# A change to a kernel

A Trainium2 kernel in raw Bass. Each change is traced through the code before it is run; then its result is given, and at the end why.

## The inputs

From the reference program:

~~~python
kernel_name = 'mk_adj_preln_d2_adj_r2_33d497'
_drawn_inputs = setup_inputs
def setup_inputs(seed: int=0):
    np.random.seed(seed)
    _w = jnp.asarray
    def _rec_inputs():
        import jax
        import jax.numpy as jnp
        _gk = jax.random.key(seed)
        x = -0.0005207 + 1.001 * jax.random.normal(jax.random.fold_in(_gk, 1), (8192, 128), jnp.float32)
        _a = jax.random.bernoulli(jax.random.fold_in(_gk, 2), 0.000244141, (8192, 8192))
        _a = jnp.logical_or(_a, jnp.swapaxes(_a, -1, -2))
        _a = jnp.logical_or(_a, jnp.eye(8192, dtype=bool))
        _af = _a.astype(jnp.float32)
        _af = _af * jax.random.uniform(jax.random.fold_in(_gk, 3), (8192, 8192), jnp.float32, 0.05, 1)
        adj = _af
        return (x, adj)
    x, adj = _rec_inputs()
    def _L0_gnn_setup():
        import jax, jax.numpy as jnp
        import numpy as np
        N = 8192
        F_IN = 128
        F_OUT = 128
        key = jax.random.key(seed)
        k1, k2, k3, k4 = jax.random.split(key, 4)
        x = jax.random.normal(k1, (N, F_IN), dtype=jnp.float32)
        adj = jax.random.uniform(k2, (N, N), dtype=jnp.float32)
        bound = 1.0 / np.sqrt(2 * F_IN)
        W = jax.random.uniform(k3, (F_OUT, 2 * F_IN), minval=-bound, maxval=bound, dtype=jnp.float32)
        b = jax.random.uniform(k4, (F_OUT,), minval=-bound, maxval=bound, dtype=jnp.float32)
        return {'x': x, 'adj': adj, 'W': W, 'b': b}
    _L0_gnn_all = _L0_gnn_setup()
    _L0_gnn_in = {k: v for k, v in _L0_gnn_all.items() if k in ('W', 'b')}
    del _L0_gnn_all
    def _L1_gnn_setup():
        import jax, jax.numpy as jnp
        import numpy as np
        N = 4096
        D = 128
        key = jax.random.key(seed)
        kx, ka, kw1, kw2 = jax.random.split(key, 4)
        x = jax.random.normal(kx, (N, D), dtype=jnp.float32)
        A = jax.random.uniform(ka, (N, N), dtype=jnp.float32)
        s = 0.05
        W1 = jax.random.normal(kw1, (D, D), dtype=jnp.float32) * s
        b1 = jnp.zeros((D,), dtype=jnp.float32)
        W2 = jax.random.normal(kw2, (D, D), dtype=jnp.float32) * s
        b2 = jnp.zeros((D,), dtype=jnp.float32)
        return {'x': x, 'A': A, 'W1': W1, 'b1': b1, 'W2': W2, 'b2': b2}
    _L1_gnn_all = _L1_gnn_setup()
    _L1_gnn_in = {k: v for k, v in _L1_gnn_all.items() if k in ('W1', 'b1', 'W2', 'b2')}
    del _L1_gnn_all
    return {'x': x, 'adj': adj, 'L0_gnn_W': _L0_gnn_in['W'], 'L0_gnn_b': _L0_gnn_in['b'], 'L1_gnn_W1': _L1_gnn_in['W1'], 'L1_gnn_b1': _L1_gnn_in['b1'], 'L1_gnn_W2': _L1_gnn_in['W2'], 'L1_gnn_b2': _L1_gnn_in['b2']}
def setup_inputs(seed=0):
    import zlib
    import numpy as np
    out = dict(_drawn_inputs(seed))
    spreads = {'L1_gnn_b1': (0.0, 0.1), 'L1_gnn_b2': (0.0, 0.1)}
    factors = {}
    for name, (base, spread) in spreads.items():
        noise = np.random.default_rng([zlib.crc32(name.encode()), seed]).standard_normal(out[name].shape)
        drawn = base * np.exp(spread * noise) if base else spread * noise
        out[name] = jnp.asarray(drawn.astype(out[name].dtype))
    for name, factor in factors.items():
        out[name] = (out[name] * factor).astype(out[name].dtype)
    return out
~~~

## The kernel

This version passes the check below.

~~~python
from collections import namedtuple
from contextlib import ExitStack
import concourse.bass as bass
from concourse import mybir
F32 = mybir.dt.float32
F32R = mybir.dt.float32r
BF16 = mybir.dt.bfloat16
ALU = mybir.AluOpType
ACT = mybir.ActivationFunctionType
P = 128
N = 8192
F = 128
R = 1024
CHUNKS = N // R
BANK = 512
HALVES = R // BANK
SLABS = R // P
PER_TILE = 2
TILES = SLABS // PER_TILE
DEPTH = 4
TILES_OF_ROWS = CHUNKS * TILES
HALF = SLABS // 2
EPS = 1e-5
LEAD_ONLY, SHARED, SIDE_ONLY, EXTRA = "lead", "shared", "side", "extra"
Block = namedtuple("Block", "chunk rows j n kind g_needed extras extra_rows slab")
LEAD = (0, 1, 0)
SIDE = (1, 0)
LATE = 2
EARLY = 2 * CHUNKS + CHUNKS // 2
FETCHED = CHUNKS - 2
def plan():
    chunks = []
    for i in range(CHUNKS):
        lead, side = (i, 0, i, 1, LEAD_ONLY), (i, 0, 0, 1, SHARED)
        if i == 0:
            runs = [(CHUNKS, [lead])]
        elif i <= 2:
            first = 3 if i == 1 else 1
            rest = CHUNKS // 2 + first + 1
            runs = [(first, [lead]), (1, [side]), (rest - i - first, [(i, 0, i + first, 1, LEAD_ONLY)]),
                    (i - 1, [(i, 0, 1, 1, SHARED)]), (CHUNKS - rest, [(i, 0, rest, 1, LEAD_ONLY)])]
        elif i == CHUNKS - 1:
            runs = [(LATE + 1, [(i, 0, i - LATE, 1, LEAD_ONLY), side]),
                    (i - 2 * LATE - 1, [(i, 0, LATE + 1, 1, SHARED)]),
                    (LATE, [(i, 0, i - LATE, 1, SIDE_ONLY)])]
        else:
            pairs = min(CHUNKS - i, i)
            runs = [(pairs, [lead, side]), (CHUNKS - i - pairs, [(i, 0, i + pairs, 1, LEAD_ONLY)]),
                    (i - pairs, [(i, 0, pairs, 1, SHARED)])]
        chunks.append((0, i, runs))
    for i in reversed(range(CHUNKS)):
        n_shared = CHUNKS - 1 - i
        runs = [(1, [(i, 0, i, 1, LEAD_ONLY)]),
                (min(n_shared, 1), [(i, 0, CHUNKS - 1, -1, SHARED)]),
                (n_shared - 1, [(i + 1, 1, i + 1, 0, EXTRA), (i, 0, CHUNKS - 2, -1, SHARED)]),
                (min(n_shared, 1) if i else 0, [(CHUNKS - 1, 0, i + 1, 0, EXTRA)])]
        chunks.append((1, i, runs))
    for i in reversed(range(CHUNKS)):
        last = 1 if i == CHUNKS - 1 else 0
        chunks.append((2, i, [(last + 1, [(i, 0, last, -1, LEAD_ONLY)])]))
    return [(sweep, i, [run for run in runs if run[0] > 0]) for sweep, i, runs in chunks]
def has_side(runs):
    return any(blk[-1] == SHARED for _, blocks in runs for blk in blocks)
def places(blk, sweep):
    if blk.kind == SHARED:
        return 0, 2
    g = LEAD[sweep] if blk.kind == LEAD_ONLY else SIDE[sweep]
    return g, g + 1
def straight_blocks(c):
    return CHUNKS if c == 0 else 2 if c < 2 * CHUNKS else 1
HALF_CHUNK = range(SLABS // 2), range(SLABS // 2, SLABS)
def ln_unit(i):
    return i + 1
def ln1_unit(c):
    return CHUNKS + 1 + c
UNITS = 2 * CHUNKS + 1
def g_count(sweep, j, kind):
    which = sweep + (kind != LEAD_ONLY)
    if which == 0:
        return ln_unit(j) + 1
    if which == 1:
        return ln1_unit(j) + 1
    return UNITS + CHUNKS - j
def build(nc, adj_t, x_rows, consts, out_rows):
    chunks = plan()
    starts = [0]
    for _, _, runs in chunks:
        starts.append(starts[-1] + sum(count * len(blocks) for count, blocks in runs))
    extras_before = [0]
    for _, _, runs in chunks:
        extras_before.append(extras_before[-1] + sum(count for count, blocks in runs for blk in blocks
                                                     if blk[-1] == EXTRA))
    final = len(chunks) - 1
    def ends_with_extra(c):
        return chunks[c][2][-1][1][-1][-1] == EXTRA
    lead_ends = starts[1:]
    lead_ends[CHUNKS - 1] -= LATE
    for c in range(len(chunks)):
        if ends_with_extra(c):
            lead_ends[c] -= 1
    late_slab = SLABS * (lead_ends[CHUNKS - 1] - starts[CHUNKS - 1])
    first_shared = []
    for _, _, runs in chunks:
        kinds = [blk[-1] for count, blocks in runs for _ in range(count) for blk in blocks]
        first_shared.append(kinds.index(SHARED) * SLABS if SHARED in kinds else None)
    freed, n = [None] * CHUNKS, starts[2 * CHUNKS - 1]
    for count, blocks in chunks[2 * CHUNKS - 1][2]:
        for t in range(count):
            for _, _, j0, dj, kind in blocks:
                if kind != EXTRA:
                    freed[j0 + dj * t] = n
                n += 1
    with ExitStack() as ctx:
        def sb(name, shape, dt=F32):
            return ctx.enter_context(nc.sbuf_tensor(name, shape, dt))
        def psum(name, shape):
            return ctx.enter_context(nc.psum_tensor(name, shape, F32))
        def sem(name):
            return ctx.enter_context(nc.semaphore(name))
        x1_dram = nc.dram_tensor("x1_rows", [CHUNKS, P, R], F32, kind="Internal").ap()
        lead_acc = psum("lead_acc", [P, 2, R])
        side_acc = psum("side_acc", [P, R])
        work_ps = psum("work_ps", [P, R])
        h_all = sb("h_all", [P, 2, N])
        part = sb("part", [P, N])
        a_ring = sb("a_ring", [P, TILES, PER_TILE, R])
        a_high = sb("a_high", [P, DEPTH, R], F32R)
        a_rest = sb("a_rest", [P, DEPTH, R], F32R)
        g_high = sb("g_high", [P, 2, SLABS, F], F32R)
        g_rest = sb("g_rest", [P, 2, SLABS, F], F32R)
        x_buf = sb("x_buf", [P, 2, R])
        s_buf = sb("s_buf", [P, R])
        o_buf = sb("o_buf", [P, 2, R])
        x_raw = part
        base = h_all[:, 1]
        stats = sb("stats", [P, SLABS, 6])
        mean_var = sb("mean_var", [P, 2, SLABS, 2])
        dev = sb("dev", [P, 2, SLABS])
        inv = sb("inv", [P, SLABS])
        shift = sb("shift", [P, SLABS])
        consts_sb = sb("consts_sb", [P, 7 * F])
        eps_col = sb("eps_col", [P, 1])
        table_ready = sb("table_ready", [P, 1])
        identity = sb("identity", [P, P])
        consts_loaded = sem("consts_loaded")
        eps_set = sem("eps_set")
        identity_set = sem("identity_set")
        tile_loaded = [sem(f"tile_loaded{v}") for v in range(TILES)]
        high_ready = sem("high_ready")
        g_high_ready = sem("g_high_ready")
        rest_ready = sem("rest_ready")
        slab_used = sem("slab_used")
        half_loaded = [sem(f"half_loaded{q}") for q in range(2)]
        rows_loaded = [sem(f"rows_loaded{i}") for i in range(CHUNKS)]
        x1_stored = [sem(f"x1_stored{p}") for p in range(2)]
        x1_back = [sem(f"x1_back{i}") for i in range(FETCHED)]
        early_loaded = [sem(f"early_loaded{v}") for v in range(TILES)]
        stats_ready = sem("stats_ready")
        var_ready = sem("var_ready")
        dev_ready = sem("dev_ready")
        inv_ready = sem("inv_ready")
        shift_ready = sem("shift_ready")
        h_ready = sem("h_ready")
        turned = sem("turned")
        turned_saved = sem("turned_saved")
        self_product = sem("self_product")
        self_saved = sem("self_saved")
        base_has_x = sem("base_has_x")
        base_ready = sem("base_ready")
        first_x1_has_x = sem("first_x1_has_x")
        sum_ready = sem("sum_ready")
        applied = sem("applied")
        applied_saved = sem("applied_saved")
        first_x1_ready = sem("first_x1_ready")
        side_saved = sem("side_saved")
        extra_saved = sem("extra_saved")
        out_ready = sem("out_ready")
        out_stored = [sem(f"out_stored{p}") for p in range(2)]
        last_out_ready = sem("last_out_ready")
        last_out_stored = sem("last_out_stored")
        block = ctx.enter_context(nc.Block())
        def cols(half):
            return slice(half * BANK, (half + 1) * BANK)
        def weights(q):
            return consts_sb[:, q * F:(q + 1) * F]
        w_self, w_layer = weights(0), [weights(1), weights(2), weights(3)]
        def bias_rows(sweep):
            return weights(4 + sweep).unsqueeze(1).to_broadcast([P, SLABS, F])
        def by_slab(rows):
            return rows.rearrange("p (s f) -> p s f", f=F)
        early_tiles = [h_all[:, 1, (CHUNKS - PER_TILE * (v + 1)) * R:(CHUNKS - PER_TILE * v) * R].rearrange(
            "p (s r) -> p s r", r=R) for v in range(TILES)]
        def slab_of(blk, u):
            tile = early_tiles[u // PER_TILE] if blk.chunk == EARLY else a_ring[:, u // PER_TILE]
            return tile[:, u % PER_TILE]
        def x1_place(c):
            i = chunks[c][1]
            return h_all[:, 0, chunk_cols(i + 2)] if i < FETCHED else x_buf[:, i % 2]
        def last_block(c):
            return SLABS * (starts[c + 1] - starts[c] - 1)
        def chunk_cols(i):
            return slice(i * R, (i + 1) * R)
        def slab_cols(s):
            return slice(s * F, (s + 1) * F)
        def side_chunks(c):
            return sum(1 for _, _, runs in chunks[:c] if has_side(runs))
        def splits_g(c):
            return c <= 2 * CHUNKS
        def run_chunk(eng, c, one_block):
            sweep, _, runs = chunks[c]
            n, extras = starts[c], extras_before[c]
            extra_rows = None
            for count, blocks in runs:
                t = 0
                while t < count and (n - starts[c] < straight_blocks(c) or count - t == 1
                                     or blocks[0][-1] == SIDE_ONLY):
                    for rows, d_rows, j, dj, kind in blocks:
                        rows += d_rows * t
                        one_block(Block(c, rows, j + dj * t, n, kind, g_count(sweep, j, kind) + abs(dj) * t,
                                        extras, extra_rows, (n - starts[c]) * SLABS))
                        n, extras = n + 1, extras + (kind == EXTRA)
                        extra_rows = rows if kind == EXTRA else None
                    t += 1
                if t == count:
                    continue
                per_turn = sum(blk[-1] == EXTRA for blk in blocks)
                with eng.Fori(0, count - t) as k:
                    for q, (rows, d_rows, j0, dj, kind) in enumerate(blocks):
                        if d_rows:
                            rows = k + (rows + t)
                        j = j0 if dj == 0 else k + (j0 + t) if dj > 0 else k * -1 + (j0 - t)
                        needed = g_count(sweep, j0, kind)
                        one_block(Block(c, rows, j, k * len(blocks) + (n + q), kind,
                                        k + (needed + t) if dj else needed,
                                        k + extras if per_turn else extras, extra_rows, None))
                        extras += kind == EXTRA
                        extra_rows = rows if kind == EXTRA else None
                n += (count - t) * len(blocks)
                extras += (count - t - 1) * per_turn
        @block.sync
        def _(sp):
            def load_block(blk):
                if blk.chunk == EARLY:
                    return
                for v in range(TILES):
                    if blk.chunk > 0 or blk.slab > 0:
                        last = 2 if blk.chunk == EARLY + 1 else 1
                        sp.wait_ge(rest_ready, blk.n * SLABS + (PER_TILE * (v + 1) - SLABS * last))
                    sp.dma_start(a_ring[:, v], adj_t[bass.ds(blk.rows * TILES_OF_ROWS + blk.j * TILES + v, 1)].rearrange(
                        "o p s r -> p (o s) r")).then_inc(tile_loaded[v], 16)
            for q in range(2):
                sp.dma_start(x_raw[:, cols(q)], x_rows[0, :, cols(q)]).then_inc(half_loaded[q], 16)
            for c in range(len(chunks)):
                run_chunk(sp, c, load_block)
            for half in range(HALVES):
                sp.wait_ge(last_out_ready, half + 1)
                sp.dma_start(out_rows[chunks[final][1], :, cols(half)], o_buf[:, final % 2, cols(half)]
                             ).then_inc(last_out_stored, 16)
            sp.wait_ge(last_out_stored, 16 * HALVES)
        @block.gpsimd
        def _(pool):
            nc.gpsimd.memset(eps_col[:], EPS).then_inc(eps_set, 1)
            pool.dma_start(x_raw[:, chunk_cols(1)], x_rows[1]).then_inc(rows_loaded[1], 16)
            pool.dma_start(consts_sb[:], consts).then_inc(consts_loaded, 16)
            nc.gpsimd.memset(identity[:], 0.0).then_inc(identity_set, 1)
            pool.wait_ge(identity_set, 1)
            nc.gpsimd.affine_select(out=identity[:], in_=identity[:], compare_op=ALU.not_equal, fill=1.0,
                                    base=0, pattern=[[-1, P]], channel_multiplier=1).then_inc(identity_set, 1)
            for i in range(2, CHUNKS):
                if i >= 3:
                    pool.wait_ge(h_ready, ln_unit(i - 3) + 1)
                pool.dma_start(x_raw[:, chunk_cols(i)], x_rows[i]).then_inc(rows_loaded[i], 16)
            for i in range(CHUNKS):
                pool.wait_ge(applied_saved, i + 1)
                if i == 0:
                    pool.wait_ge(first_x1_ready, 1)
                pool.dma_start(x1_dram[i], x_buf[:, i % 2]).then_inc(x1_stored[i % 2], 16)
            for p in range(2):
                pool.wait_ge(x1_stored[p], 16 * (CHUNKS // 2))
            for j in reversed(range(1, CHUNKS)):
                pool.wait_ge(slab_used, SLABS * (freed[j] + 1))
                if j >= 2:
                    pool.dma_start(h_all[:, 0, chunk_cols(j)], x1_dram[j - 2]).then_inc(x1_back[j - 2], 16)
                if j == 1 or j % PER_TILE == 0:
                    v = (CHUNKS - 1 - j) // PER_TILE
                    pool.dma_start(early_tiles[v], adj_t[chunks[EARLY][1] * TILES_OF_ROWS + v]
                                   ).then_inc(early_loaded[v], 16)
            for c in range(2 * CHUNKS, final):
                pool.wait_ge(out_ready, c - 2 * CHUNKS + 1)
                pool.dma_start(out_rows[chunks[c][1]], o_buf[:, c % 2]).then_inc(out_stored[c % 2], 16)
            for p in range(2):
                pool.wait_ge(out_stored[p], 16 * len(range(2 * CHUNKS + p, final, 2)))
        @block.scalar
        def _(act):
            def deviation(k, slabs):
                act.wait_ge(var_ready, k + 1)
                nc.scalar.activation(dev[:, k % 2, slabs.start:slabs.stop],
                                     mean_var[:, k % 2, slabs.start:slabs.stop, 1], ACT.Sqrt, bias=eps_col[:, 0:1]
                                     ).then_inc(dev_ready, 1)
            def norm_rows(k, out, rows, slabs, last):
                act.wait_ge(shift_ready, k + 1)
                for s in slabs:
                    a = nc.scalar.activation(out[:, slab_cols(s)], rows[:, slab_cols(s)], ACT.Relu,
                                             bias=shift[:, s:s + 1], scale=inv[:, s:s + 1])
                if s == last:
                    a.then_inc(h_ready, 1)
            def norm_x(k, i, slabs, last=SLABS - 1):
                norm_rows(k, h_all[:, 0, chunk_cols(i)], x_raw[:, chunk_cols(i)], slabs, last)
            def norm_x1(c, slabs):
                norm_rows(ln1_unit(c), h_all[:, 1, chunk_cols(c)], x_buf[:, c % 2], slabs, SLABS - 1)
            def save_turned(i):
                act.wait_ge(turned, i + 1)
                if i >= 2:
                    act.wait_ge(self_product, i - 1)
                nc.scalar.activation(o_buf[:, i % 2], work_ps[:], ACT.Copy).then_inc(turned_saved, 1)
            def save_self(i):
                act.wait_ge(self_product, i + 1)
                nc.scalar.activation(base[:, chunk_cols(i)], side_acc[:], ACT.Copy).then_inc(self_saved, 1)
            def save_sum(c):
                act.wait_ge(slab_used, SLABS * lead_ends[c])
                if c:
                    act.wait_ge(applied, c)
                nc.scalar.activation(s_buf[:], lead_acc[:, c % 2], ACT.Copy).then_inc(sum_ready, 1)
            def split_block(blk):
                a, b = places(blk, chunks[blk.chunk][0])
                for u in range(SLABS):
                    if u % PER_TILE == 0:
                        if blk.chunk == EARLY:
                            act.wait_ge(early_loaded[u // PER_TILE], 16)
                        else:
                            act.wait_ge(tile_loaded[u // PER_TILE], blk.n * 16 + (16 if blk.chunk < EARLY else 0))
                    if blk.chunk > 0 or blk.slab > 0 or u >= DEPTH:
                        act.wait_ge(slab_used, blk.n * SLABS + (u + 1 - DEPTH))
                    nc.scalar.activation(a_high[:, u % DEPTH], slab_of(blk, u), ACT.Copy).then_inc(high_ready, 1)
                    if u % HALF == 0 and splits_g(blk.chunk):
                        if blk.chunk == 0 and blk.slab == 0:
                            act.wait_ge(h_ready, u // HALF + 1)
                        elif u == 0:
                            act.wait_ge(h_ready, blk.g_needed)
                        nc.scalar.activation(
                            g_high[:, a:b, u:u + HALF].rearrange("p g s f -> p g (s f)"),
                            h_all[:, a:b, bass.ds(blk.j * R + u * F, HALF * F)], ACT.Copy
                        ).then_inc(g_high_ready, 1)
                    if blk.slab is not None:
                        steps_after(blk.chunk, blk.slab + u)
            def save_side(c):
                sweep, i, runs = chunks[c]
                if has_side(runs):
                    act.wait_ge(slab_used, SLABS * (starts[c + 1] - ends_with_extra(c)))
                    if sweep == 0:
                        act.wait_ge(base_ready, c + 1)
                    else:
                        act.wait_ge(sum_ready, c + 1)
                    nc.scalar.activation(part[:, chunk_cols(i)], side_acc[:], ACT.Copy).then_inc(side_saved, 1)
            def relu(c):
                act.wait_ge(applied_saved, c + 1)
                nc.scalar.activation(h_all[:, 0, chunk_cols(chunks[c][1])], o_buf[:, c % 2], ACT.Relu
                                     ).then_inc(h_ready, 1)
            def steps_after(c, slab):
                if c == 0:
                    b, u = slab // SLABS, slab % SLABS
                    if b == 0:
                        if u == 1:
                            norm_x(1, 0, HALF_CHUNK[1])
                        if u == 2:
                            deviation(2, range(SLABS))
                        if u >= 4:
                            norm_x(2, 1, range(2 * u - 8, 2 * u - 6))
                    elif b + 1 < CHUNKS:
                        if u == 1:
                            deviation(ln_unit(b + 1), range(SLABS))
                        if 3 <= u <= 6:
                            norm_x(ln_unit(b + 1), b + 1, range(2 * u - 6, 2 * u - 4))
                    if u == 4 and b >= 1:
                        save_self(b - 1)
                    if u == 7:
                        save_turned(b)
                elif c < CHUNKS:
                    if slab == 3:
                        save_sum(c - 1)
                    if c == 1:
                        if slab == 4:
                            save_self(CHUNKS - 1)
                        if slab == 17:
                            deviation(ln1_unit(0), range(SLABS))
                        if 19 <= slab <= 22:
                            norm_x1(0, range(2 * slab - 38, 2 * slab - 36))
                    else:
                        if slab == 5:
                            save_side(c - 1)
                        if slab == 10:
                            deviation(ln1_unit(c - 1), range(SLABS))
                        if 12 <= slab <= 15:
                            norm_x1(c - 1, range(2 * slab - 24, 2 * slab - 22))
                    if c == CHUNKS - 1:
                        late = slab - late_slab
                        if late == 3:
                            save_sum(c)
                        if late == 9:
                            deviation(ln1_unit(c), range(SLABS))
                        if 11 <= late <= 14:
                            norm_x1(c, range(2 * late - 22, 2 * late - 20))
                else:
                    if slab == 5 and not ends_with_extra(c - 1):
                        save_side(c - 1)
                    if CHUNKS < c <= 2 * CHUNKS and slab == (14 if ends_with_extra(c - 1) else 6):
                        relu(c - 1)
                    if ends_with_extra(c) and slab == last_block(c) + 5:
                        save_side(c)
            act.wait_ge(eps_set, 1)
            nc.scalar.activation(table_ready[:], eps_col[:], ACT.Sqrt)
            deviation(0, HALF_CHUNK[0])
            deviation(1, HALF_CHUNK[1])
            norm_x(0, 0, HALF_CHUNK[0], HALF - 1)
            for c in range(len(chunks)):
                run_chunk(act, c, split_block)
        @block.vector
        def _(dve):
            def slab_stats(k, rows, slabs, last=SLABS - 1):
                if slabs.start == 0 and k:
                    dve.wait_ge(var_ready, k)
                for s in slabs:
                    bn = nc.vector.bn_stats(stats[:, s], rows[:, slab_cols(s)])
                if s == last:
                    bn.then_inc(stats_ready, 1)
            def variance(k, slabs):
                dve.wait_ge(stats_ready, k + 1)
                if k >= 2:
                    dve.wait_ge(dev_ready, k - 1)
                for s in slabs:
                    bn = nc.vector.bn_aggr(mean_var[:, k % 2, s], stats[:, s])
                bn.then_inc(var_ready, 1)
            def row_shift(k, slabs):
                some = slice(slabs.start, slabs.stop)
                if k:
                    dve.wait_ge(h_ready, k)
                dve.wait_ge(dev_ready, k + 1)
                nc.vector.reciprocal(inv[:, some], dev[:, k % 2, some]).then_inc(inv_ready, 1)
                dve.wait_ge(inv_ready, k + 1)
                nc.vector.scalar_tensor_tensor(out=shift[:, some], in0=mean_var[:, k % 2, some, 0], scalar=-1.0,
                                               in1=inv[:, some], op0=ALU.mult, op1=ALU.mult
                                               ).then_inc(shift_ready, 1)
            def x1_stats(c, slabs):
                if c:
                    dve.wait_ge(applied_saved, c + 1)
                else:
                    dve.wait_ge(first_x1_ready, 1)
                slab_stats(ln1_unit(c), x_buf[:, c % 2], slabs)
            def x_stats(i, slabs):
                if slabs.start == 0:
                    dve.wait_ge(rows_loaded[i], 16)
                slab_stats(ln_unit(i), x_raw[:, chunk_cols(i)], slabs)
            def base_plus_x(i):
                dve.wait_ge(self_saved, i + 1)
                nc.vector.tensor_tensor(base[:, chunk_cols(i)], base[:, chunk_cols(i)], x_raw[:, chunk_cols(i)], ALU.add
                                        ).then_inc(base_has_x, 1)
            def plus_bias(rows, sweep):
                return nc.vector.tensor_tensor(by_slab(rows), by_slab(rows), bias_rows(sweep), ALU.add)
            def first_output(c):
                dve.wait_ge(applied, c + 1)
                if c >= 2:
                    dve.wait_ge(x1_stored[c % 2], 16 * (c // 2))
                nc.vector.tensor_tensor(x_buf[:, c % 2], work_ps[:], base[:, chunk_cols(c)], ALU.add
                                        ).then_inc(applied_saved, 1)
            def split_block(blk):
                a, b = places(blk, chunks[blk.chunk][0])
                for u in range(SLABS):
                    dve.wait_ge(high_ready, blk.n * SLABS + (u + 1))
                    rest = nc.vector.tensor_tensor(a_rest[:, u % DEPTH], slab_of(blk, u),
                                                   a_high[:, u % DEPTH].bitcast(F32), ALU.subtract)
                    if u % HALF == 0 and splits_g(blk.chunk):
                        dve.wait_ge(g_high_ready, blk.n * 2 + (u // HALF + 1))
                        rest = nc.vector.tensor_tensor(
                            g_rest[:, a:b, u:u + HALF].rearrange("p g s f -> p g (s f)"),
                            h_all[:, a:b, bass.ds(blk.j * R + u * F, HALF * F)],
                            g_high[:, a:b, u:u + HALF].rearrange("p g s f -> p g (s f)").bitcast(F32),
                            ALU.subtract)
                    rest.then_inc(rest_ready, 1)
                    if blk.slab is not None:
                        steps_after(blk.chunk, blk.slab + u)
                    if u == 3 and blk.extra_rows is not None:
                        save_extra(blk.extra_rows, blk.chunk, blk.n, blk.extras)
            def finish_sum(c, some=slice(0, R)):
                sweep, i, _ = chunks[c]
                dve.wait_ge(slab_used, SLABS * lead_ends[c])
                dve.wait_ge(applied, c)
                acc = lead_acc[:, c % 2, some]
                if sweep == 1 and i == 0:
                    nc.vector.tensor_copy(s_buf[:, some], acc).then_inc(sum_ready, 1)
                else:
                    dve.wait_ge(side_saved, side_chunks(CHUNKS) if sweep == 1 else side_chunks(2 * CHUNKS))
                    if sweep == 2:
                        dve.wait_ge(extra_saved, extras_before[-1])
                    nc.vector.tensor_tensor(s_buf[:, some], acc, part[:, chunk_cols(i)][:, some], ALU.add
                                            ).then_inc(sum_ready, 1)
            def add_bias(c):
                dve.wait_ge(applied, c + 1)
                if c < 2 * CHUNKS + 2:
                    if c >= CHUNKS + 2:
                        dve.wait_ge(h_ready, UNITS + c - CHUNKS - 1)
                else:
                    dve.wait_ge(out_stored[c % 2], 16 * (c // 2 - CHUNKS))
                nc.vector.tensor_tensor(by_slab(o_buf[:, c % 2]), by_slab(work_ps[:]), bias_rows(chunks[c][0]), ALU.add
                                        ).then_inc(applied_saved, 1)
            def relu_plus_x1(c, some=slice(0, R), late=0):
                dve.wait_ge(applied_saved, c + 1 + late)
                if chunks[c][1] < FETCHED:
                    dve.wait_ge(x1_back[chunks[c][1]], 16)
                return nc.vector.scalar_tensor_tensor(out=o_buf[:, c % 2, some], in0=o_buf[:, c % 2, some], scalar=0.0,
                                                      in1=x1_place(c)[:, some], op0=ALU.max, op1=ALU.add)
            def save_extra(rows, c, n, number):
                dve.wait_ge(slab_used, n * SLABS)
                where = part[:, bass.ds(rows * R, R)]
                if c == CHUNKS + 1:
                    nc.vector.tensor_copy(where, work_ps[:]).then_inc(extra_saved, 1)
                else:
                    dve.wait_ge(side_saved, side_chunks(c))
                    dve.wait_ge(extra_saved, number + -1)
                    nc.vector.tensor_tensor(where, work_ps[:], where, ALU.add).then_inc(extra_saved, 1)
            def steps_after(c, slab):
                if c == 0:
                    b, u = slab // SLABS, slab % SLABS
                    if b == 0:
                        if u == 0:
                            row_shift(1, HALF_CHUNK[1])
                        if u == 1:
                            x_stats(1, range(SLABS))
                            variance(2, range(SLABS))
                        if u == 3:
                            row_shift(2, range(SLABS))
                        if u >= 4:
                            x_stats(2, range(2 * u - 8, 2 * u - 6))
                        if u == 7:
                            variance(3, range(SLABS))
                    else:
                        if u == 2 and b + 1 < CHUNKS:
                            row_shift(ln_unit(b + 1), range(SLABS))
                        if b + 2 < CHUNKS:
                            x_stats(b + 2, range(u, u + 1))
                            if u == 7:
                                variance(ln_unit(b + 2), range(SLABS))
                elif c < CHUNKS:
                    if c == 1:
                        if slab == 7:
                            first_output(0)
                        if slab == 9:
                            dve.wait_ge(applied_saved, 1)
                            nc.vector.tensor_tensor(x_buf[:, 0], x_buf[:, 0], x_raw[:, chunk_cols(0)], ALU.add
                                                    ).then_inc(first_x1_has_x, 1)
                        if slab == 11:
                            dve.wait_ge(first_x1_has_x, 1)
                            plus_bias(x_buf[:, 0], 0).then_inc(first_x1_ready, 1)
                        if slab == 13:
                            x1_stats(0, HALF_CHUNK[0])
                        if slab == 15:
                            x1_stats(0, HALF_CHUNK[1])
                            variance(ln1_unit(0), range(SLABS))
                        if slab == 18:
                            row_shift(ln1_unit(0), range(SLABS))
                        if slab == 26:
                            base_plus_x(1)
                        if slab == 28:
                            dve.wait_ge(base_has_x, 1)
                            plus_bias(base[:, chunk_cols(1)], 0).then_inc(base_ready, 2)
                    else:
                        if slab == 7:
                            first_output(c - 1)
                        if slab == 8:
                            x1_stats(c - 1, range(SLABS))
                            variance(ln1_unit(c - 1), range(SLABS))
                        if slab == 11:
                            row_shift(ln1_unit(c - 1), range(SLABS))
                        if slab == 12:
                            base_plus_x(c)
                        if slab == 14:
                            dve.wait_ge(base_has_x, c)
                            plus_bias(base[:, chunk_cols(c)], 0).then_inc(base_ready, 1)
                    if c == CHUNKS - 1:
                        late = slab - late_slab
                        if late == 7:
                            first_output(c)
                        if late == 8:
                            x1_stats(c, range(SLABS))
                            variance(ln1_unit(c), range(SLABS))
                        if late == 10:
                            row_shift(ln1_unit(c), range(SLABS))
                elif c > CHUNKS:
                    if slab == 2 and not ends_with_extra(c - 1):
                        finish_sum(c - 1)
                    if ends_with_extra(c) and slab == last_block(c) + 3:
                        finish_sum(c)
                    if slab == 8 and ends_with_extra(c - 1):
                        save_extra(CHUNKS - 1, c - 1, starts[c], extras_before[c])
                    if slab == (13 if ends_with_extra(c - 1) else 5):
                        add_bias(c - 1)
                    if slab == 6 and c > 2 * CHUNKS:
                        relu_plus_x1(c - 1).then_inc(out_ready, 1)
            for q, slabs in enumerate(HALF_CHUNK):
                dve.wait_ge(half_loaded[q], 16)
                if q:
                    dve.wait_ge(var_ready, 1)
                slab_stats(q, x_raw[:, chunk_cols(0)], slabs, slabs[-1])
                variance(q, slabs)
            row_shift(0, HALF_CHUNK[0])
            for c in range(len(chunks)):
                if c == 1:
                    dve.wait_ge(consts_loaded, 16)
                run_chunk(dve, c, split_block)
            for half in range(HALVES):
                finish_sum(final, cols(half))
            for half in range(HALVES):
                out = o_buf[:, final % 2, cols(half)]
                dve.wait_ge(applied, final + 1 + half)
                if half == 0:
                    dve.wait_ge(out_stored[final % 2], 16 * (final // 2 - CHUNKS))
                nc.vector.tensor_tensor(by_slab(out), by_slab(work_ps[:, cols(half)]),
                                        bias_rows(2)[:, 0:HALF], ALU.add).then_inc(applied_saved, 1)
                relu_plus_x1(final, cols(half), half).then_inc(last_out_ready, 1)
        @block.tensor
        def _(pe):
            def turn(i):
                pe.wait_ge(h_ready, ln_unit(i) + 1)
                if i:
                    pe.wait_ge(turned_saved, i)
                for s in range(SLABS):
                    mm = nc.tensor.transpose(work_ps[:, s * P:(s + 1) * P],
                                             h_all[:, 0, i * R + s * F:i * R + (s + 1) * F], identity[:])
                mm.then_inc(turned, 1)
            def by_weights(out, turned_rows, w, slabs=range(SLABS)):
                for s in slabs:
                    mm = nc.tensor.matmul(out[:, slab_cols(s)], turned_rows[:, s * P:(s + 1) * P], w,
                                          start=True, stop=True)
                return mm
            def self_term(i):
                pe.wait_ge(turned_saved, i + 1)
                if i:
                    pe.wait_ge(self_saved, i)
                by_weights(side_acc, o_buf[:, i % 2], w_self).then_inc(self_product, 1)
            def apply_weights(c):
                pe.wait_ge(sum_ready, c + 1)
                if c:
                    pe.wait_ge(applied_saved, c)
                if extras_before[c + 1]:
                    pe.wait_ge(extra_saved, extras_before[c + 1])
                by_weights(work_ps, s_buf, w_layer[chunks[c][0]]).then_inc(applied, 1)
            def product_block(blk):
                c = blk.chunk
                sweep = chunks[c][0]
                opens_lead = blk.slab == 0
                opens_side = blk.kind == SHARED and blk.slab is not None and blk.slab == first_shared[c]
                if blk.kind == LEAD_ONLY:
                    accs = [(LEAD[sweep], lead_acc[:, c % 2], opens_lead)]
                elif blk.kind == SHARED:
                    accs = [(LEAD[sweep], lead_acc[:, c % 2], opens_lead), (SIDE[sweep], side_acc[:], opens_side)]
                elif blk.kind == SIDE_ONLY:
                    accs = [(SIDE[sweep], side_acc[:], False)]
                else:
                    accs = [(SIDE[sweep], work_ps[:], True)]
                if opens_lead and c >= 2:
                    pe.wait_ge(sum_ready, c - 1)
                if opens_side:
                    if side_chunks(c):
                        pe.wait_ge(side_saved, side_chunks(c))
                    else:
                        pe.wait_ge(self_saved, CHUNKS)
                if blk.kind == EXTRA:
                    pe.wait_ge(h_ready, blk.g_needed)
                    if c > CHUNKS + 1:
                        pe.wait_ge(extra_saved, blk.extras)
                for u in range(SLABS):
                    pe.wait_ge(rest_ready, blk.n * SLABS + (u + 1))
                    for g, acc, opens in accs:
                        for w, a in ((g_high, a_high), (g_high, a_rest), (g_rest, a_high)):
                            for half in range(HALVES):
                                mm = nc.tensor.matmul(
                                    acc[:, cols(half)], w[:, g, u], a[:, u % DEPTH, cols(half)],
                                    start=opens and u == 0 and (w, a) == (g_high, a_high),
                                    stop=False, skip_group_check=True)
                    mm.then_inc(slab_used, 1)
                    if blk.slab is not None:
                        steps_after(c, blk.slab + u)
            def steps_after(c, slab):
                if c == 0:
                    b, u = slab // SLABS, slab % SLABS
                    if u == 2:
                        turn(b)
                    if u == 7:
                        self_term(b)
                elif c < CHUNKS:
                    if slab == 2:
                        apply_weights(c - 1)
                    if c == CHUNKS - 1 and slab == late_slab + 2:
                        apply_weights(c)
                elif c > CHUNKS:
                    if slab == (10 if ends_with_extra(c - 1) else 2):
                        apply_weights(c - 1)
            pe.wait_ge(identity_set, 2)
            pe.wait_ge(consts_loaded, 16)
            for c in range(len(chunks)):
                if c == 1:
                    pe.wait_ge(turned_saved, CHUNKS)
                run_chunk(pe, c, product_block)
            for half in range(HALVES):
                pe.wait_ge(sum_ready, final + 1 + half)
                if half == 0:
                    pe.wait_ge(applied_saved, final)
                by_weights(work_ps, s_buf, w_layer[2], HALF_CHUNK[half]).then_inc(applied, 1)
def kernel(x, adj, L0_gnn_W, L0_gnn_b, L1_gnn_W1, L1_gnn_b1, L1_gnn_W2, L1_gnn_b2):
    import numpy as np
    import concourse.bacc as bacc
    from concourse.bass_utils import run_bass_kernel_spmd
    adj_t = np.asarray(adj).reshape(CHUNKS, R, TILES_OF_ROWS, PER_TILE, P).transpose(0, 2, 4, 3, 1)
    adj_t = adj_t.reshape(CHUNKS * TILES_OF_ROWS, P, PER_TILE, R)
    w0_t = np.asarray(L0_gnn_W).T
    biases = np.concatenate([np.asarray(b) for b in (L0_gnn_b, L1_gnn_b1, L1_gnn_b2)])
    arrays = {
        "adj_t": adj_t,
        "x_rows": np.asarray(x).reshape(CHUNKS, SLABS, P, F).transpose(0, 2, 1, 3).reshape(CHUNKS, P, R),
        "consts": np.concatenate([w0_t[:F], w0_t[F:], np.asarray(L1_gnn_W1), np.asarray(L1_gnn_W2),
                                  np.broadcast_to(biases, (P, 3 * F))], axis=1),
    }
    arrays = {k: np.ascontiguousarray(v) for k, v in arrays.items()}
    nc = bacc.Bacc("TRN2", target_bir_lowering=False, num_devices=1)
    ins = [nc.dram_tensor(f"in_{k}", v.shape, mybir.dt.from_np(v.dtype), kind="ExternalInput").ap()
           for k, v in arrays.items()]
    out_rows = nc.dram_tensor("out_rows", [CHUNKS, P, R], F32, kind="ExternalOutput").ap()
    build(nc, *ins, out_rows)
    r = run_bass_kernel_spmd(nc, [{f"in_{k}": v for k, v in arrays.items()}], core_ids=[0])
    out = r.results[0]["out_rows"].reshape(CHUNKS, P, SLABS, F).transpose(0, 2, 1, 3)
    return np.ascontiguousarray(out).reshape(N, F)
~~~

## The check

Each version is built for the chip and then run in the instruction-level simulator with its race detector on. The run must end, and the outputs must be finite and agree with the reference within bounds. A version can fail by a data race, a semaphore race, a deadlock, NaN or inf, wrong values, a read of memory that it has not written, or a refusal by the build. The simulator fills memory that was never written with NaN and refuses most reads of bytes that still belong to an earlier tile. The race detector takes semaphore waits and drains, with what follows from them, as order. Queue order serves between TensorE's matmuls and transposes, except in the row-tile case below; on another engine it does not order a compute instruction's write after an earlier compute instruction's read, whatever the distance. It also counts as data races, when nothing orders them, two engines on one PSUM bank and 32-partition quadrant, reads included; two matmuls from different row tiles of one tiling mode into one bank and quadrant; and two Pool instructions in which different Q7 cores both read or both write the same 16 partitions, the cores being counted from each operand's start partition. A wait on an engine's compute instruction covers its earlier compute instructions. Most reads of SBUF or PSUM bytes last written under another tensor's name are refused, padding included.

## Change 1, to the kernel above

~~~diff
--- before.py
+++ after.py
@@ -20,6 +20,7 @@
 DEPTH = 4
 TILES_OF_ROWS = CHUNKS * TILES
 HALF = SLABS // 2
+ROWS = P // 2
 EPS = 1e-5
 LEAD_ONLY, SHARED, SIDE_ONLY, EXTRA = "lead", "shared", "side", "extra"
 Block = namedtuple("Block", "chunk rows j n kind g_needed extras extra_rows slab")
@@ -671,11 +672,13 @@
                     pe.wait_ge(rest_ready, blk.n * SLABS + (u + 1))
                     for g, acc, opens in accs:
                         for w, a in ((g_high, a_high), (g_high, a_rest), (g_rest, a_high)):
-                            for half in range(HALVES):
+                            for first, swapped in ((0, 0), (1, 0), (1, 1), (0, 1)):
+                                rows = slice(first * ROWS, (first + 1) * ROWS)
+                                half = first ^ swapped
                                 mm = nc.tensor.matmul(
-                                    acc[:, cols(half)], w[:, g, u], a[:, u % DEPTH, cols(half)],
-                                    start=opens and u == 0 and (w, a) == (g_high, a_high),
-                                    stop=False, skip_group_check=True)
+                                    acc[:, cols(half)], w[rows, g, u], a[rows, u % DEPTH, cols(half)],
+                                    start=opens and u == 0 and (w, a) == (g_high, a_high) and not swapped,
+                                    stop=False, skip_group_check=True, tile_position=(first * ROWS, 0))
                     mm.then_inc(slab_used, 1)
                     if blk.slab is not None:
                         steps_after(c, blk.slab + u)
~~~

### Trace

1. The diff, hunk by hunk.
   - Hunk 1 adds `ROWS = P // 2`, which is 64. No buffer is touched.
   - Hunk 2, in `product_block`: the two matmuls per (w, a) pair, K=128, become four with K=64. They read partition halves of `g_high`/`g_rest` and `a_high`/`a_rest` and write `lead_acc`, `side_acc` or `work_ps`. `start` gains `and not swapped`, and `tile_position=(first * ROWS, 0)` is new. `slab_used` still goes on the last `mm`.

2. `ROWS` as a name: the builder functions use `rows` in lower case. Inside `product_block`, the new local `rows` hides nothing used there, since the block's row index is read as `blk.rows` and only by the sync engine. This closes on `def product_block(blk)`, which has no other `rows`.

3. The four trips for one (w, a), with A = bank of `cols(0)` and B = bank of `cols(1)`:
   - (0,0): first 0, half 0: partitions 0-63 into A.
   - (1,0): first 1, half 1: partitions 64-127 into B.
   - (1,1): first 1, half 0: partitions 64-127 into A.
   - (0,1): first 0, half 1: partitions 0-63 into B.
   Each bank receives both K halves once, so the sum over 128 contraction rows is complete. Three pairs give 12 matmuls per accumulator per slab, 24 for a SHARED block.

4. Are operands legal? `w[rows, g, u]` is [64, 128] and `a[rows, u % DEPTH, cols(half)]` is [64, 512], both starting at partition 0 or 64. The tile row 0 or 64 equals the operands' start partition, and the output starts at partition 0, matching column 0. The output is 512 fp32, 2048 bytes, one bank. The Trainium skill (TensorE, on what picks the tile position) requires this agreement, and it holds. That page does not mention a ban on float32r with a row tile, so a refusal remains a small unknown.

5. Does the start flag lose a partial sum? On an opening slab with (g_high, a_high), trip (0,0) starts A and trip (1,0) starts B. Trips (1,1) and (0,1) have start False and would add onto those. If the order is program order, each bank is cleared once before its first addition, and the values are right. The output has M=128, so all four quadrants are cleared and covered. This depends on order between (0,0) and (1,1), which come from different row tiles.

6. What orders (0,0) before (1,1)? Both write bank A, on all four quadrants. One is in row tile 0, the other in row tile 64, in the same 64-row mode. The lines between them are only trip (1,0), a matmul of row tile 64 into B. The wait ahead of a slab's matmuls is `pe.wait_ge(rest_ready, blk.n * SLABS + (u + 1))`, once per slab, and the sole increment on these matmuls is `mm.then_inc(slab_used, 1)` after them. No PE wait on a matmul's completion falls between.

7. Could trip (1,0) carry the order? It makes (1,1) follow (1,0) in row tile 64 by queue order, but (1,0) itself is not ordered after the completion of (0,0); those two are meant to run together. So no chain leads from (0,0) to (1,1). The Trainium skill (PSUM, bank collisions) says different row tiles may not access one bank at the same time, that software must synchronise them, and that two such writes raise the collision error or give wrong sums. The TensorE page reports matmuls ending in program order, but the check accepts queue order except across row tiles, so that does not close this.

8. Other places of the same kind.
   - (1,0) and (0,1) both write B from different row tiles, unordered likewise.
   - Across pairs, (1,1) of (g_high, a_high) and (0,0) of (g_high, a_rest) both write A, again across tiles.
   - First trip: chunk 0, block 0, u=0, `rest_ready` wait 1, into `lead_acc[:, 0]`. Every later slab repeats it, inside `Fori` as well; in the last sweep too.

9. Semaphore counts: `slab_used` rises once per slab as before, so a block still adds 8. Readers such as `save_sum` wait for `SLABS * lead_ends[c]`. The increment sits on trip (0,1), row tile 0, and the last row-tile-64 matmul is the one before it; a wait on an engine's compute instruction covers its earlier compute instructions. The ring reuse of `a_high`, four deep, therefore keeps its cover, and no wait is left short. No deadlock follows.

10. Weighing: values, counts, shapes and start flags hold in program order. The certain fault is two row tiles writing one PSUM bank and quadrant with no wait between, met in the very first slab's first four matmuls. A build refusal of the float32r row tile would come earlier but nothing printed supports it. The forecast is a data race on the accumulator banks.

Verdict before the run: it fails with a data race (chance of passing: 5 in 100).

### Result

The version failed with a data race.

~~~text
PsumBankConflict: PSUM bank conflict (core 0): PE WRITE(lead_acc) and the earlier PE WRITE(lead_acc) both use PSUM bank 0, partitions 0-31, and nothing orders them: the earlier instruction is PE instruction #1 and engine PE is only synchronized with PE instructions through #0. PSUM collision: two Tensor Engine matmuls from different row tiles (stationary operands at SBUF partitions 0 and 64, tiling mode 64x128) write the same PSUM bank quadrant (partitions 0-127 and 0-127) without ordering. The PE array runs different row tiles of one tiling mode concurrently; on trn2 this is NRT error 1004 (PSUM_COLLISION) at 4 or more fp32 columns per matmul and silently wrong sums at 1-2 columns.
Prior Instruction I-8682 :  PE Matmult wait:S[rest_ready]>=1 out=[dt.float32@lead_acc_set:[[2048, 128], [1, 512]]] in=[dt.float32r@a_high_set:[[4096, 64], [1, 512]], dt.float32r@g_high_set:[[2048, 64], [1, 128]]] start_tensor_calc=True stop_tensor_calc=False tile_size=(64, 128) tile_position=(0, 0) 
Current Instruction I-8684 :  PE Matmult out=[dt.float32@lead_acc_set:[[2048, 128], [1, 512]]] in=[dt.float32r@a_high_set+262144:[[4096, 64], [1, 512]], dt.float32r@g_high_set+131072:[[2048, 64], [1, 128]]] start_tensor_calc=False stop_tensor_calc=False tile_size=(64, 128) tile_position=(64, 0) 
~~~

## Trying a fix

Steps 6 to 8 found this. I-8682 is trip (0,0), row tile 0; I-8684 is trip (1,1), row tile 64, also into `lead_acc` bank 0. PE is synchronized only through #0, the former is #1. A completion wait must separate each change of tile-to-bank pairing, for every accumulator.

~~~diff
--- before.py
+++ after.py
@@ -152,4 +152,5 @@
         rest_ready = sem("rest_ready")
         slab_used = sem("slab_used")
+        pairing_done = sem("pairing_done")
         half_loaded = [sem(f"half_loaded{q}") for q in range(2)]
         rows_loaded = [sem(f"rows_loaded{i}") for i in range(CHUNKS)]
@@ -671,13 +672,17 @@
                 for u in range(SLABS):
                     pe.wait_ge(rest_ready, blk.n * SLABS + (u + 1))
-                    for g, acc, opens in accs:
-                        for w, a in ((g_high, a_high), (g_high, a_rest), (g_rest, a_high)):
-                            for first, swapped in ((0, 0), (1, 0), (1, 1), (0, 1)):
-                                rows = slice(first * ROWS, (first + 1) * ROWS)
-                                half = first ^ swapped
-                                mm = nc.tensor.matmul(
-                                    acc[:, cols(half)], w[rows, g, u], a[rows, u % DEPTH, cols(half)],
-                                    start=opens and u == 0 and (w, a) == (g_high, a_high) and not swapped,
-                                    stop=False, skip_group_check=True, tile_position=(first * ROWS, 0))
+                    for later, swapped in enumerate((u % 2, 1 - u % 2)):
+                        if later:
+                            mm.then_inc(pairing_done, 1)
+                            pe.wait_ge(pairing_done, blk.n * SLABS + (u + 1))
+                        for g, acc, opens in accs:
+                            for w, a in ((g_high, a_high), (g_high, a_rest), (g_rest, a_high)):
+                                for first in range(2):
+                                    rows = slice(first * ROWS, (first + 1) * ROWS)
+                                    half = first ^ swapped
+                                    mm = nc.tensor.matmul(
+                                        acc[:, cols(half)], w[rows, g, u], a[rows, u % DEPTH, cols(half)],
+                                        start=opens and u == 0 and (w, a) == (g_high, a_high) and not swapped,
+                                        stop=False, skip_group_check=True, tile_position=(first * ROWS, 0))
                     mm.then_inc(slab_used, 1)
                     if blk.slab is not None:
~~~

Each slab keeps one tile-to-bank pairing for all products, waits for it, then swaps. Odd slabs reverse the pairings, so slab and block boundaries change none. Slab 0 starts unswapped, so each bank is cleared first. `pairing_done` gains eight per block whatever its kind, matching its wait inside `Fori`. The remaining risk is whether an increment on row tile 64 covers row tile 0 for the detector; the check's rule says it does, so passing is likely. Chance of passing: 88 in 100.

The patched version passed the check.

The run confirms that the one wait per slab orders every row-tile pair the detector checks, and that an increment on the row-tile-64 matmul covers the tile-0 matmul before it. It does not test the alternation of pairings alone, and the patched version was not run on a chip. The patch cures the fault and keeps all products as K=64 row tiles. It gives up overlap across the swap inside each slab.

## Why change 1 failed

The deciding rule is in the check's text and the Trainium skill's PSUM page: queue order does not serve between two row tiles of one tiling mode that write one bank and quadrant. The kernel before the change used K=128 matmuls with no row tiles, so queue order sufficed.

A chip would be harmed too: the PSUM page measured error 1004 at 4 or more fp32 columns, and these matmuls write 512.

The trace in hindsight. The forecast was right. Steps 6 and 7 decided it: they name the pair of trips on bank A and dismiss both queue order and trip (1,0) as a chain. The counts of step 3 hold. Step 4's doubt about float32r row tiles is settled as far as the build and the check go: the patched version still uses them and passed. Step 8's further pairs, (1,0) with (0,1) and those across products, are not in the message; the patched version puts its completion wait between the two matmuls of each. Step 5's start flags keep their form in the patched version, whose unswapped matmuls come first in slab 0, and its outputs agreed with the reference; the failing order's own values were not shown.

To carry over. When a matmul is split over K into row tiles, list which tile writes which PSUM bank and quadrant; two different row tiles of one tiling mode on one bank and quadrant need a wait on a completion semaphore, or a drain, between them, because queue order does not serve there.
